# A change to a kernel

A Trainium2 kernel in Tile. Each change is traced through the code before it is run; then its result is given, and at the end why.

## The inputs

The reference program's inputs, by name, type and shape:

~~~text
x: float32 [2708, 256]
adj: float32 [2708, 2708]
L0_gnn_W: float32 [256, 256]
L0_gnn_B: float32 [256]
L0_ffn_Wg: float32 [256, 8]
L0_ffn_bg: float32 [8]
L0_ffn_W1: float32 [8, 256, 1024]
L0_ffn_b1: float32 [8, 1024]
L0_ffn_W2: float32 [8, 1024, 256]
L0_ffn_b2: float32 [8, 256]
L1_gnn_W: float32 [256, 256]
L1_gnn_b: float32 [256]
L1_ffn_W1: float32 [256, 1024]
L1_ffn_b1: float32 [1024]
L1_ffn_Wg: float32 [1024, 8]
L1_ffn_bg: float32 [8]
L1_ffn_Wd: float32 [8, 1024, 256]
L1_ffn_bd: float32 [8, 256]
L2_gnn_W: float32 [256, 256]
L2_gnn_attn_src: float32 [1, 256]
L2_gnn_attn_dst: float32 [1, 256]
L2_ffn_Wr: float32 [256, 8]
L2_ffn_br: float32 [8]
L2_ffn_W1: float32 [8, 256, 512]
L2_ffn_b1: float32 [8, 512]
L2_ffn_W2: float32 [8, 512, 256]
L2_ffn_b2: float32 [8, 256]
L2_ffn_gamma: float32 [256]
L2_ffn_beta: float32 [256]
L3_gnn_W: float32 [256, 256]
L3_gnn_a_l: float32 [4, 64]
L3_gnn_a_r: float32 [4, 64]
L3_ffn_weight: float32 [256, 256]
L3_ffn_bias: float32 [256]
~~~

## The kernel

This version passes the check below. Parts that the changes do not touch are left out, as marked.

~~~python
from contextlib import ExitStack
import concourse.bass as bass
import concourse.tile as tile
from concourse import mybir
from concourse.masks import make_identity
from concourse._compat import with_exitstack
F32 = mybir.dt.float32
U8 = mybir.dt.uint8
I32 = mybir.dt.int32
AF = mybir.ActivationFunctionType
ALU = mybir.AluOpType
AX = mybir.AxisListType
P = 128
N = 2708
# ... lines 15 to 17 left out
NT = (N + P - 1) // P
W = 512
Q = P // 4
FULL, LAST = N // P, N % P
SKIP = Q - LAST
assert 0 < LAST <= Q and FULL == NT - 1
GROUPS = [range(0, 9), range(9, 16), range(16, NT)]
GROUPS1 = [range(0, 8), range(8, 16), range(16, NT)]
GMAX = max(len(q) for q in GROUPS)
CHUNKS = [(c, min(W, N - c)) for c in range(0, N, W)]
EPS = 1e-5
BIG = 1e30
def rows(t):
    return min(P, N - t * P)
# ... lines 32 to 34 left out
def load_tiles(nc, dst, tiles, src, first=0):
    done = []
    full = [t for t in tiles if rows(t) == P]
    if full:
        t0, m = full[0], len(full)
        done.append(nc.sync.dma_start(
            dst[:, t0 - first : t0 - first + m, :],
            src[t0 * P : (t0 + m) * P, :].rearrange("(t p) d -> p t d", p=P)))
    for t in tiles:
        if rows(t) < P:
            done.append(nc.sync.dma_start(dst[: rows(t), t - first, :],
# ... lines 46 to 48 left out
def adj_ffn4(ctx: ExitStack, tc: tile.TileContext, a: dict, out: bass.AP):
    nc = tc.nc
    v, s, g, te = nc.vector, nc.scalar, nc.gpsimd, nc.tensor
    const = ctx.enter_context(tc.tile_pool(name="const", reuse_waits="tile", bufs=1))
# ... lines 53 to 69 left out
    ident = const.tile([P, P], F32, name="ident")
    make_identity(nc, ident)
# ... lines 72 to 79 left out
    fold = const.tile([P, Q], F32, name="fold")
    v.tensor_reduce(fold[:, :, None], ident.rearrange("p (q z) -> p z q", z=Q), AX.X, ALU.add)
# ... lines 82 to 97 left out
    def pin(last=None):
        pinned.append(tc.keep_in_program_order(
# ... lines 100 to 119 left out
    def stats(tiles, src=None, by_log=False):
        G = len(tiles)
# ... lines 122 to 135 left out
    def norm_to(dst, t, i, st):
        v.tensor_scalar(dst, x[: rows(t), t, :], st[0][: rows(t), i, 0:1],
                        st[1][: rows(t), i : i + 1], op0=ALU.subtract, op1=ALU.mult)
    shifts = []
    def shift(st, G):
        nb = small.tile([P, G], F32, name="nb", tag=f"nb{G}", bufs=2)
        i = v.scalar_tensor_tensor(nb, st[0][:, :, 0], -1.0, st[1], op0=ALU.mult, op1=ALU.mult)
        shifts.append(i.ins.name)
        return nb
    def turn_to(xT, xn, r, bank=None):
        p = ps_tmp() if bank is None else bank
        for c in range(DC):
            te.transpose(p[:, c * P : c * P + r], xn[:, c * P : (c + 1) * P], ident[:r, :r])
# ... lines 149 to 167 left out
    def norm_stretch(xT, c0, w, by_log=False):
        own = tiles_of(c0, w)
        st = stats([t for t, _, _ in own], by_log=by_log)
        nb = shift(st, len(own)) if by_log else None
        for i, (t, k, r) in enumerate(own):
            xn = work.tile([P, D], F32, name="xn")[:r]
            if by_log:
                s.activation(xn, x[:r, t, :], AF.Identity, scale=st[1][:r, i : i + 1],
                             bias=nb[:r, i : i + 1])
            else:
                norm_to(xn, t, i, st)
            turn_to(xT[:, :, k : k + r], xn, r)
        return own
    def times(xT, k, r, w_sb, n, bank=None):
        p = ps_tmp() if bank is None else bank
        for c in range(DC):
            te.matmul(p[:r, :n], lhsT=xT[:, c, k : k + r], rhs=w_sb[:, c, :n],
                      start=(c == 0), stop=(c == DC - 1))
        return p[:r, :n]
    def score_columns(wa, n0, vec, nh, col):
        dk = D // nh
        for c in range(DC):
            o = work.tile([P, D], F32, name="o")
            v.tensor_tensor(o, wa[:, c, :n0], vec, ALU.mult)
            v.tensor_reduce(wa[:, c, col : col + nh], o.rearrange("p (h d) -> p h d", h=nh),
                            AX.X, ALU.add)
    def last_sums(p, cols, values, n):
        for j in range(NT):
            r, z = rows(j), j % 4 * Q
            te.matmul(p[z : z + Q, :n], lhsT=cols[:r, j, :], rhs=values(j, r), start=(j < 4),
                      stop=(j >= NT - 4), tile_position=(0, z))
        o = work.tile([P, D + 1], F32, name="last", bufs=1)
        s.copy(o[:, :n], p[:, :n])
        p = ps_tmp()
        te.matmul(p[:LAST, :n], lhsT=fold[:, SKIP:], rhs=o[:, :n], start=True, stop=True)
        return p[:LAST, :n]
    def spread_out(values):
        n = values.shape[1]
        p = ps_tmp()
        for z in range(0, P, Q):
            te.matmul(p[z : z + Q, :n], lhsT=ident[:LAST, :Q], rhs=values[:LAST, :], start=True,
                      stop=True, tile_position=(0, z))
        s.copy(values, p[:, :n])
    def last_rows(dst, parts):
        g.memset(dst, 1.0)
        for q, k, c0, w in parts:
            nc.sync.dma_start(dst[q * Q : q * Q + LAST, k : k + w],
                              a["adjT"][FULL * P :, c0 : c0 + w])
    def last_product(p, q, weights, k, values, stop=True):
        te.matmul(p, lhsT=weights[q * Q : q * Q + LAST, k : k + P],
                  rhs=values[q * Q : q * Q + LAST, : p.shape[1]], start=False, stop=stop,
                  tile_position=(q * Q, 0))
    def by_turns(own):
        return [(n, t, k) for z in range(2) for n, (t, k, _) in enumerate(own) if n % 2 == z]
    def last_columns(dst):
# ... lines 223 to 229 stand in the diff
        c = gt.tile([P, nt, E], F32, name="g_c", tag=f"g_c{nt}")
        v.tensor_tensor(c, vals, mx.to_broadcast([P, nt, E]), ALU.is_ge)
        v.tensor_tensor(c, c, rev.to_broadcast([P, nt, E]), ALU.mult)
        cm = gt.tile([P, nt, 1], F32, name="g_cm", tag=f"g_cm{nt}")
        v.tensor_reduce(cm, c, AX.X, ALU.max)
        oh = gt.tile([P, nt, E], F32, name="g_oh", tag=f"g_oh{nt}")
        v.tensor_tensor(oh, c, cm.to_broadcast([P, nt, E]), ALU.is_equal)
        return oh, mx
    def softmax8(gt, vals, nt):
        mx = gt.tile([P, nt, 1], F32, name="s_mx", tag=f"s_mx{nt}")
        v.tensor_reduce(mx, vals, AX.X, ALU.max)
        e = gt.tile([P, nt, E], F32, name="s_e", tag=f"s_e{nt}")
        v.tensor_tensor(e, vals, mx.to_broadcast([P, nt, E]), ALU.subtract)
        lnexp(e, e, AF.Exp)
        sm = gt.tile([P, nt, 1], F32, name="s_sm", tag=f"s_sm{nt}")
        v.tensor_reduce(sm, e, AX.X, ALU.add)
        v.reciprocal(sm, sm)
        v.tensor_tensor(e, e, sm.to_broadcast([P, nt, E]), ALU.mult)
        return e
    def top2_weights(gt, vals, nt):
        oh1, v1 = first_max(gt, vals, nt)
        rest = gt.tile([P, nt, E], F32, name="g_rest", tag=f"g_rest{nt}")
        v.scalar_tensor_tensor(rest, oh1, -BIG, vals, op0=ALU.mult, op1=ALU.add)
        oh2, v2 = first_max(gt, rest, nt)
        e2 = gt.tile([P, nt, 1], F32, name="g_e2", tag=f"g_e2{nt}")
        v.tensor_tensor(e2, v2, v1, ALU.subtract)
        lnexp(e2, e2, AF.Exp)
        w1 = gt.tile([P, nt, 1], F32, name="g_w1", tag=f"g_w1{nt}")
        v.tensor_scalar(w1, e2, 1.0, None, op0=ALU.add)
        v.reciprocal(w1, w1)
        v.tensor_tensor(e2, e2, w1, ALU.mult)
        return (oh1, w1), (oh2, e2)
    def hidden(hT, xnT, w1, b1, c0, w, HC):
        for f in range(HC):
            p = ps_tmp()
            for c in range(DC):
                te.matmul(p[:, :w], lhsT=w1[:, c, f * P : (f + 1) * P], rhs=xnT[:, c, c0 : c0 + w],
                          start=(c == 0), stop=(c == DC - 1))
            i = s.activation(hT[:, f, :w], p[:, :w], AF.Gelu, bias=b1(f))
        return i
    def running(dst, vec, first):
        v.tensor_tensor_scan(dst, all_ones[:, :E], vec, first, ALU.mult, ALU.add)
    def route(pool, hot, G, first_row, last_rows, known):
        m = pool.tile([P, G + 1, E], F32, name="r_m")
        v.memset(m[:, G, :], 0.0)
        if len(hot) > 1:
            v.tensor_tensor(m[:, :G, :], hot[0], hot[1], ALU.add)
        else:
            v.tensor_copy(m[:, :G, :], hot[0])
        if last_rows < P:
            v.tensor_tensor(m[:, G - 1, :], m[:, G - 1, :], tail_ok.to_broadcast([P, E]), ALU.mult)
# ... lines 281 to 294 left out
        known.append((None, total))
        at = pool.tile([P, G, len(hot)], F32, name="r_at")
        for k, oh in enumerate(hot):
            to = pool.tile([P, G, E], F32, name="r_to")
            v.tensor_tensor(to, oh, pos, ALU.mult)
            v.tensor_reduce(at[:, :, k : k + 1], to, AX.X, ALU.add)
        ix = pool.tile([P, G, len(hot)], I32, name="r_ix")
        v.tensor_copy(ix, at)
        return ix
    def blocks(pool, brief, known, NB, B, name, done=None, full=False):
        M = B // P
        most = (N + B - 1) // B
# ... lines 307 to 310 left out
        for i, (start, held) in enumerate(known[:-1]):
            if was is None:
                v.tensor_tensor(vec[:, 1, :], start, held, ALU.subtract)
# ... lines 314 to 316 left out
            v.tensor_tensor(move, start, held, ALU.subtract)
            v.tensor_tensor(vec[:, 2 * i + 1, :], move, was, ALU.subtract)
            v.tensor_copy(vec[:, 2 * i, :], held)
# ... lines 320 to 326 left out
        v.tensor_tensor(c, rest[:, :, None].to_broadcast([P, E, most]),
                        steps[B, full][:, None, :most].to_broadcast([P, E, most]), ALU.is_gt)
# ... lines 329 to 375 left out
    def scatter(dst, ix, src, bound, group):
        i = g.indirect_dma_start(out=dst, out_offset=bass.IndirectOffsetOnAxis(ap=ix, axis=0),
# ... lines 378 to 381 left out
        scattered.setdefault(group, []).append(i.ins)
# ... lines 383 to 386 left out
    def gather(dst, src, ix, bound, group, past):
        i = g.indirect_dma_start(out=dst, out_offset=None, in_=src,
# ... lines 389 to 394 left out
    def expert_of(item):
        return nc.values_load(item[0][0][0:1, item[1] : item[1] + 1], engines=[mybir.EngineType.SP],
                              min_val=0, max_val=E - 1,
                              skip_runtime_bounds_check_because="at most E - 1 by a minimum")
    class Blocks:
        def __init__(self, pool, given, weights):
            self.pool, self.given = pool, given
            self.weights, self.ahead, self.rows, self.at = weights, [], [], [0, 0]
            self.late = None
            self.ik, self.ok = "taken0", "given0"
        def fetch(self, item):
            self.ahead.append(self.weights(self.at[0], expert_of(item)))
            self.at[0] += 1
        def fetch_rows(self, item):
            (_, ix, _), b, past, src, full = item
            pool, bufs = (self.pool, 2) if self.at[1] % 5 < 2 else (self.late, 3)
            self.at[1] += 1
# ... lines 412 to 416 left out
            self.rows.append(xs)
        def turn(self, pool, xs, after=None):
            xT = pool.tile([P, DC, 2 * P], F32, name="xTs", bufs=2)
            p = pools["psum"].tile([P, W], F32, name="turned", bufs=1)
            for k in range(2):
                for c in range(DC):
                    i = te.transpose(p[:, (c * 2 + k) * P : (c * 2 + k + 1) * P],
                                     xs[:, k, c * P : (c + 1) * P], ident)
# ... lines 425 to 472 left out
    class Units(Blocks):
# ... lines 474 to 481 left out
        def fetch_names(self, item):
# ... lines 483 to 486 left out
            self.named.append((m, src.shape[0]))
        def fetch_rows(self):
# ... lines 489 to 494 left out
            self.rows.append((m, h))
        def turn(self, pool, h):
            hT = pool.tile([P, HC, P], F32, name="hTs", bufs=3)
            for f in range(0, HC, 4):
                p = ps_acc()
                for i in range(4):
                    te.transpose(p[:, i * P : (i + 1) * P], h[:, (f + i) * P : (f + i + 1) * P], ident)
# ... lines 502 to 555 left out
    before = const.tile([P, P], F32, name="before")
    v.memset(before, 1.0)
    g.affine_select(before, before, pattern=[[1, P]], compare_op=ALU.is_gt, fill=0.0, base=0,
# ... lines 559 to 566 left out
    taken = [tc.dram_tile([2 * N, XW], F32, name="taken0"), tc.dram_tile([N, 2], F32, name="taken1")]
    given = [tc.dram_tile([2 * N, D], F32, name="given0"), tc.dram_tile([N, D], F32, name="given1")]
# ... lines 569 to 572 left out
    held = sum(rows(t) for q in GROUPS[:-1] for t in q)
    NA, MOST = 9, (2 * N - E) // (2 * P) + E
    assert NA <= -(-(2 * held - E * (2 * P - 1)) // (2 * P))
    ALWAYS = 15
    with ExitStack() as l0:
        hw = l0.enter_context(tc.tile_pool(name="h0", side="right", reuse_waits="tile", bufs=1))
# ... lines 579 to 592 left out
        gp = gnn.enter_context(tc.tile_pool(name="g0", reuse_waits="tile", bufs=3))
# ... lines 594 to 602 left out
        def send(tiles):
            G = len(tiles)
# ... lines 605 to 614 left out
            for i, t in enumerate(tiles):
# ... lines 616 to 624 left out
                gated.append(made.ins.name)
# ... lines 626 to 631 left out
            for i, t in enumerate(tiles):
                r = rows(t)
                for k in range(2):
                    scatter(taken[0], ix[:r, i, k : k + 1], xr[:r, i, k, :], 2 * N - 1, "taken0")
# ... lines 636 to 664 left out
        for tiles in GROUPS:
            end = tiles is GROUPS[-1]
            own = [(t, (t - tiles[0]) * P, P) for t in tiles if t < FULL]
# ... lines 668 to 672 left out
            for j in range(FULL):
                r = rows(j)
                ad = gp.tile([P, GMAX * P], F32, name="adrow", bufs=5)[:r, :w]
                i = nc.sync.dma_start(ad, a["adjT"][j * P : j * P + r, c0 : c0 + w])
                reads.append(i.ins.name)
                if begin and j % 2 == 0:
                    for t0 in (j,) if j < FULL - 3 else (j, j + 2) if j == FULL - 3 else ():
                        front(t0)
                if begin and j == FULL - 2:
                    spread_out(msg[:, FULL, :])
                if j == (FULL - 2 if begin else 12):
                    cols = [gp.tile([P, GMAX * P], F32, name=name, tag=name, bufs=bufs)[
                        :, : (1 + max(k for _, k in places.values())) * P]
                            for name, bufs in (("adrow", 5), ("y", 3), ("wt", 4))]
                    last_rows(cols[0], [(places[n][0], places[n][1] * P, c0 + n * P,
                                         min(2, len(own) - n) * P) for n in range(0, len(own), 2)])
                    weigh(*cols, P)
                    for n, t, _ in by_turns(own):
                        last_product(acc[n // 2][:, n % 2, :], places[n][0], cols[2],
                                     places[n][1] * P, msg[:, FULL, :], False)
# ... lines 693 to 695 left out
                for p, pair in zip(acc, pairs):
                    for n in pair:
# ... lines 698 to 700 left out
                        te.matmul(p[:q, n - pair[0], :], lhsT=wt[:, k : k + q],
                                  rhs=msg[:r, j, :], start=(j == 0 and n == pair[0]),
                                  stop=(j == FULL - 1 and n == pair[-1]))
                if end and j == 2:
                    cols = [gp.tile([P, GMAX * P], F32, name=name, tag=name, bufs=bufs)[
                        :, : NT * Q].rearrange("p (t c) -> p t c", c=Q)
                            for name, bufs in (("adrow", 5), ("y", 3), ("wt", 4))]
                    last_columns(cols[0])
                    weigh(*cols, P)
                    last = last_sums(acc[-1].rearrange("p k d -> p (k d)"), cols[2],
                                     lambda j, r: msg[:r, j, :], D)
                    v.tensor_tensor(x[:LAST, FULL, :], x[:LAST, FULL, :], last, ALU.add)
                if end and j == NT - 5:
                    past = list(scattered["taken0"])
                    items = [(full, b, past, taken[0][: 2 * held], True) for b in range(NA)]
# ... lines 716 to 719 left out
            for p, pair in zip(acc, pairs):
                if pair[0] == len(own):
                    continue
                t, m, q = own[pair[0]][0], len(pair), own[pair[-1]][2]
                v.tensor_tensor(x[:q, t : t + m, :], x[:q, t : t + m, :], p[:q, :m, :], ALU.add)
            if end:
# ... lines 726 to 729 left out
                    tc.tile_pool(name="c0", side="right", reuse_waits="tile", bufs=1))
                hcs.append(hc)
                own_rows.append(behind_gate.enter_context(
# ... lines 733 to 743 left out
        cs = hp.tile([P, N], F32, name="cs")
        left, read = [], []
        halves = [(j, c0) for j in range(NT) for c0 in (0, N // 2)]
# ... lines 747 to 749 left out
        def beside(b):
            if b == NA + 3:
                left.append(blocks_left(rest[2], MOST))
            while read:
                j, c0, ad = read.pop(0)
                r, sums = rows(j), cs[:, c0 : c0 + N // 2]
# ... lines 756 to 759 left out
            while halves and len(read) < (3 if b < NA else 2):
                j, c0 = halves.pop(0)
                ad = hp.tile([P, N // 2], F32, name="adhalf", bufs=3)
                behind_outputs(nc.sync.dma_start(
                    ad[: rows(j)], a["adjT"][j * P : j * P + rows(j), c0 : c0 + N // 2]))
                read.append((j, c0, ad))
# ... lines 766 to 768 left out
        for q, t0, t1 in ((P, 0, FULL), (LAST, FULL, NT)):
# ... lines 770 to 777 left out
    mp = ctx.enter_context(tc.tile_pool(name="mask", reuse_waits="tile", bufs=1))
    mask = mp.tile([P, NT, N], U8, name="mask")
    diag = mp.tile([P, NT, P], U8, name="diag")
    known = [(None, none)]
    held = sum(rows(t) for q in GROUPS1[:-1] for t in q)
    NA, MOST = 9, (N - E) // P + E + 1
    assert NA <= -(-(held - E * (P - 1)) // P)
    ALWAYS = 15
    with ExitStack() as l1:
# ... lines 787 to 798 left out
        gp = gnn.enter_context(tc.tile_pool(name="g1", reuse_waits="tile", bufs=2))
        wg = gt.tile([P, HC, Q], F32, name="wg", bufs=1)
# ... lines 801 to 806 left out
        def both(tiles):
            for t0 in tiles[::2]:
# ... lines 809 to 812 left out
                for some, r in ([(two, P)] if rows(two[-1]) == P else
                                [(two[:-1], P), (two[-1:], rows(two[-1]))]):
                    if not some:
                        continue
                    xs = x[:r, some[0] : some[-1] + 1, :]
                    for k in range(2):
                        i = v.tensor_tensor(xs, xs, o[:r, some[0] - t0 : some[-1] + 1 - t0,
# ... lines 820 to 825 left out
        def send1(tiles):
            G = len(tiles)
# ... lines 828 to 832 left out
            for i0 in range(0, G, 2):
# ... lines 834 to 843 left out
                for f in range(HC):
                    q = f % 4 * Q
                    te.matmul(p[q : q + Q, :w], lhsT=wg[:, f, :], rhs=hT[:, f, :w],
                              start=(f < 4), stop=(f >= HC - 4), tile_position=(0, q))
# ... lines 848 to 850 left out
                for i, k, r in own:
                    o = p[:r, (i - i0) * E : (i - i0 + 1) * E]
                    te.matmul(o, lhsT=lT[:, k : k + r], rhs=fold[:, :E], start=True, stop=True)
                    v.tensor_tensor(lg[:r, i, :], o, bg[:r], ALU.add)
                for i, k, r in own:
                    t, h = tiles[i], gt.tile([P, HC * P], F32, name="hrow", bufs=2)
                    for f in range(0, HC, 4):
                        p = ps_tmp()
                        for z in range(4):
                            te.transpose(p[:r, z * P : (z + 1) * P], hT[:, f + z, k : k + r], ident)
                        v.tensor_copy(h[:r, f * P : (f + 4) * P], p[:r, :])
                    g.dma_start(hid[t * P : t * P + r, :], h[:r])
            pin()
            probs = softmax8(gt, lg, G)
            sel, best = first_max(gt, probs, G)
            g.tensor_copy(names[:, :, 0:1].bitcast(I32), choice1[:, t0 : t0 + G, :])
            v.tensor_copy(names[:, :, 1:2], best)
            ix = route(gt, (sel,), G, t0 * P, rows(tiles[-1]), known)
            for i, t in enumerate(tiles):
                r = rows(t)
                scatter(taken[1], ix[:r, i, :], names[:r, i, :], N - 1, "taken1")
        psum_pool(sums, 4, 0)
        gsum = sums.enter_context(
            tc.tile_pool(name="gsum", reuse_waits="tile", bufs=1, space=bass.MemoryType.PSUM))
        norm_project(gp, w_l1,
                     lambda t, r, p: s.activation(sup[:r, t, :], p, AF.Copy,
                                                  scale=deg[:r, t : t + 1]), both, True)
        hid = tc.dram_tile([N, HC * P], F32, name="hid")
        work1 = Units(hw, given[1], weights1, hid)
        for tiles in GROUPS1:
            end = tiles is GROUPS1[-1]
            own = [(t, (t - tiles[0]) * P, P) for t in tiles if t < FULL]
            c0, w = tiles[0] * P, own[-1][1] + P
            pairs = banks(tiles)
            acc = [gsum.tile([P, 2, D], F32, name="acc2", bufs=4) for _ in pairs]
            def grow(p, t, m, q):
                o = work.tile([P, 2, D], F32, name="o2", bufs=2)[:q, :m, :]
                v.tensor_tensor(o, p, deg[:q, t : t + m, None].to_broadcast([q, m, D]), ALU.mult)
                v.tensor_tensor(o, o, b_l1[:q, None, :].to_broadcast([q, m, D]), ALU.add)
                v.scalar_tensor_tensor(x[:q, t : t + m, :], o, 0.0, x[:q, t : t + m, :],
                                       op0=ALU.max, op1=ALU.add)
            for j in range(NT):
                r = rows(j)
                if j == FULL:
                    r = P
                    if tiles is GROUPS1[0]:
                        spread_out(sup[:, FULL, :])
                ad = gp.tile([P, 8 * P], F32, name="adrow", tag="adrow", bufs=4)[:r, :w]
                if j < FULL:
                    nc.sync.dma_start(ad, a["adjT"][j * P : j * P + r, c0 : c0 + w])
                else:
                    last_rows(ad, [(q, 0, c0, w) for q in range(P // Q)])
                v.tensor_scalar(mask[:r, j, c0 : c0 + w], ad, 0.0, None, op0=ALU.is_gt)
                for t, k, q in own:
                    if t == j:
                        v.tensor_tensor(ad[:, k : k + r], ad[:, k : k + r], ident[:r, :r], ALU.add)
                        v.tensor_scalar(diag[:r, j, :r], ad[:, k : k + r], 0.0, None, op0=ALU.is_gt)
                if end and j == NT - 5:
                    past = list(scattered["taken1"])
                    work1.begin([(full, b, past, taken[1][:held], True) for b in range(NA)])
                if end and j == 2:
                    cols = gp.tile([P, 8 * P], F32, name="adlast", tag="adrow", bufs=4)[
                        :, : NT * Q].rearrange("p (t c) -> p t c", c=Q)
# ... lines 914 to 923 stand in the diff
                if j == FULL:
                    for n, t, k in by_turns(own):
                        last_product(acc[n // 2][:, n % 2, :], n // 2, ad, k, sup[:, FULL, :],
                                     n == pairs[n // 2][-1])
                    continue
                for p, pair in zip(acc, pairs):
                    for n in pair:
                        if n == len(own):
                            continue
                        _, k, q = own[n]
                        te.matmul(p[:q, n - pair[0], :], lhsT=ad[:, k : k + q],
                                  rhs=sup[:r, j, :], start=(j == 0 and n == pair[0]), stop=False)
            for p, pair in zip(acc, pairs):
                if pair[0] < len(own):
                    t, m = own[pair[0]][0], len(pair)
                    grow(p[:, :m, :], t, m, P)
            if end:
                sums.close()
                gnn.close()
                psum_pool(l1, 3, 3)
                wbs["pool"] = l1.enter_context(
                    tc.tile_pool(name="w1", side="right", reuse_waits="tile", bufs=1))
                hc = l1.enter_context(
                    tc.tile_pool(name="c1", side="right", reuse_waits="tile", bufs=1))
                work1.more()
            send1(tiles)
            if tiles is GROUPS1[-2]:
                full = blocks(hw, gt, known, NA, P, "A", full=True)
        rest = blocks(hw, gt, known, MOST - NA, P, "B", done=full[2])
        gate.close()
        past = list(scattered["taken1"])
        items = [(rest, b, past, taken[1], False) for b in range(ALWAYS)]
        more = [(rest, b, past, taken[1], False) for b in range(ALWAYS, MOST - NA)]
        left = []
        def beside(b):
            if b == NA + 4:
                left.append(blocks_left(rest[2], MOST))
                as_bc = row_bc(work, "L2_gnn_attn_src", D, "elu_e")
                ad_bc = row_bc(work, "L2_gnn_attn_dst", D, "elu_e")
                g.dma_start(w_l2[:, :, :D], a["L2_gnn_WT"].rearrange("(c p) n -> p c n", p=P))
                score_columns(w_l2, D, as_bc, 1, D)
                score_columns(w_l2, D, ad_bc, 1, D + 1)
        work1.run(hc, items, beside)
        work1.run_rest(hc, more, left[0], ALWAYS)
    def elu_add(o, t, q):
        e = work.tile([P, D], F32, name="elu_e")[:q]
        v.tensor_scalar(e, o, 0.0, None, op0=ALU.min)
        lnexp(e, e, AF.Exp)
        v.scalar_tensor_tensor(x[:q, t, :], o, 0.0, x[:q, t, :], op0=ALU.max, op1=ALU.add)
        v.scalar_tensor_tensor(x[:q, t, :], e, -1.0, x[:q, t, :], op0=ALU.add, op1=ALU.add)
    def row_scores(kept, scores, t0, n):
        p = ps_tmp()
        te.transpose(p[:n, :P], scores, ident)
# ... lines 977 to 979 left out
    def row_factor(dst, kept, h, t0, n):
        nc.sync.dma_start(dst.rearrange("p (t c) -> p t c", c=P), kept[t0 : t0 + n, h : h + 1, :]
                          .rearrange("t h c -> h t c").to_broadcast([P, n, P]))
        lnexp(dst, dst, AF.Exp, scale=0.8)
    NH, DK, WIDE = 4, D // 4, 2 * W
    with tc.tile_pool(name="t3", reuse_waits="tile", bufs=1) as t3:
        arena = t3.tile([P, DC * N], F32, name="arena")
# ... lines 987 to 1009 left out
        with tc.tile_pool(name="g2", reuse_waits="tile", bufs=1) as gp:
            hh = gp.tile([P, NT, D + 1], F32, name="hh")
            G = gp.tile([P, NT, 1], F32, name="G")
# ... lines 1013 to 1015 left out
            for tiles in FOURS:
# ... lines 1017 to 1031 left out
                for i, (t, k, r) in enumerate(own):
                    ps.append(times(xT, k, r, w_l2, D + 2, ps_acc()))
# ... lines 1034 to 1041 left out
            spread_out(hh[:, FULL, :])
            spread_out(G[:, FULL, :])
# ... lines 1044 to 1061 left out
            def turned(t, q, summed=None):
# ... lines 1063 to 1068 left out
                for c in range(DC):
                    te.transpose(p[:, c * P : c * P + q], xn[:, c * P : (c + 1) * P], ident[:q, :q])
                    dst, src = xnT[:, c, t * P : t * P + q], p[:, c * P : c * P + q]
                    if summed is None:
                        s.copy(dst, src)
                    else:
                        s.activation(dst, src, AF.Copy, accum_out=xsum[:, c, summed : summed + 1])
# ... lines 1076 to 1081 left out
            v.tensor_scalar(wr, wr, 1.0 / N, None, op0=ALU.mult)
            t0, seen, todo = 0, 0, []
            for n in (5, 5, 5, 4, 2):
# ... lines 1085 to 1088 left out
                for j in range(NT):
                    r = P
                    e = gp.tile([P, 5 * P], F32, name="e", bufs=4)
                    v.scalar_tensor_tensor(e[:r, :w], Rb[:r, c0 : c0 + w], G[:r, j, :],
                                           mask[:r, j, c0 : c0 + w], op0=ALU.max, op1=ALU.mult)
                    for n, ((t, k, q), p) in enumerate(zip(own, acc)):
                        if j == FULL:
                            last_product(p[:, : D + 1], n % 4, e, k, hh[:, FULL, :])
# ... lines 1097 to 1102 left out
                if c0 == 0:
                    score_columns(wa, D, row_bc(work, "L3_gnn_a_r", D, "elu_e"), NH, D)
                    score_columns(wa, D, row_bc(work, "L3_gnn_a_l", D, "elu_e"), NH, D + NH)
                    es = gp.tile([P, NT, Q], F32, name="es")
                    v.tensor_tensor(es[:, :FULL], Rb[:, None, N - Q : N].to_broadcast([P, FULL, Q]),
                                    G[:, :FULL].to_broadcast([P, FULL, Q]), ALU.max)
                    v.tensor_tensor(es[:, :FULL], es[:, :FULL], mask[:, :FULL, N - Q :], ALU.mult)
                    v.scalar_tensor_tensor(es[:LAST, FULL], Rb[:LAST, N - Q : N], G[:LAST, FULL],
                                           mask[:LAST, FULL, N - Q :], op0=ALU.max, op1=ALU.mult)
                    made.append(result(FULL, LAST, last_sums(
                        ps_tmp(), es, lambda j, r: hh[:r, j, :], D + 1)))
                if t0 == FULL:
                    break
                for it in made:
# ... lines 1117 to 1119 left out
                    todo.append(rest)
# ... lines 1121 to 1147 left out
            most = float(-(-N * 5 // (4 * E))) / N
# ... lines 1149 to 1153 left out
            v.tensor_tensor(over[:, :, :E], them, it, ALU.is_gt)
# ... lines 1155 to 1160 left out
            at = gp.tile([P, 2, 1], F32, name="at")
            o = gp.tile([P, 2, E], F32, name="oe")
            v.tensor_tensor(o, picked, count[:, None, :E].to_broadcast([P, 2, E]), ALU.mult)
            v.tensor_reduce(at, o, AX.X, ALU.add)
            ix = tp.tile([P, 2], I32, name="ix")
            v.tensor_copy(ix, at[:, :, 0])
# ... lines 1167 to 1185 left out
        gp = g3.enter_context(tc.tile_pool(name="g3", reuse_waits="tile", bufs=1))
        wh = gp.tile([P, NT, NH, DK + 1], F32, name="wh")
        g.memset(wh[:, NT - 1], 0.0)
        G = gp.tile([P, NT, NH, 1], F32, name="G")
        slow = arena[:, : 4 * WIDE].rearrange("p (b k n) -> p b k n", b=2, k=2)
        dT = arena[:, 4 * WIDE : 4 * WIDE + 2 * W].rearrange("p (b n) -> p b n", b=2)
        stretches = [[(c, W) for c in (c0, c0 + W)] for c0 in range(0, N - WIDE, WIDE)]
        rest = N - len(stretches) * WIDE
        first = (rest // 2 + P - 1) // P * P
        stretches.append([(N - rest, first), (N - rest + first, rest - first)])
        turns = [(halves, pair) for halves in stretches for pair in range(2)]
        def next_rows(m):
            halves, pair = turns[m]
            c0, w = halves[0][0], sum(q for _, q in halves)
            for k in range(2):
                n = (w + P - 1) // P
                row_factor(slow[:, m % 2, k, : n * P], kept3, 2 * pair + k, c0 // P, n)
            return slow[:, m % 2]
        def factors(t0, t1):
            lnexp(G[:, t0:t1, :, 0], wh[:, t0:t1, :, DK], AF.Exp, scale=-0.8)
            lnexp(wh[:, t0:t1, :, DK], wh[:, t0:t1, :, DK], AF.Exp)
        H2 = 512
        H2C = H2 // P
        with tc.tile_pool(name="h2", reuse_waits="tile", bufs=2) as hp:
# ... lines 1210 to 1231 left out
            v.scalar_tensor_tensor(wd[:, 0, :], picked[:, 0, :], wts[:, 0, :], o, op0=ALU.mult,
                                   op1=ALU.add)
            p = ps_tmp()
            te.transpose(p[:E, :P], wd[:, 0, :], ident)
            wT = hp.tile([E, P], F32, name="wT")
            v.tensor_copy(wT, p[:E, :P])
            p = ps_tmp()
            te.matmul(p[:, :D], lhsT=wT, rhs=b2, start=True, stop=True)
            bias = hp.tile([P, D], F32, name="b2w", bufs=1)
            v.tensor_copy(bias, p[:, :D])
            def units(c0, w):
                hT = []
                for k in range(2):
                    h = hp.tile([P, H2C, W], F32, name="hT", bufs=2)
                    i = hidden(h, xnT, w1[:, k], lambda f: b1s[:, k, f : f + 1], c0, w, H2C)
                    hT.append(h)
                return hT, i
            def outputs(own, hT, y):
                for i, (t, q0, r) in enumerate(own):
                    p = ps_acc()
                    for k in range(2):
                        for f in range(H2C):
                            te.matmul(p[:r, :D], lhsT=hT[k][:, f, q0 : q0 + r], rhs=w2[:, k, f, :],
                                      start=(k + f == 0), stop=(k == 1 and f == H2C - 1))
                    v.scalar_tensor_tensor(y[:r, i, :], x[:r, t, :], mrs[:r, t, 1:2], p[:r, :D],
                                           op0=ALU.mult, op1=ALU.add)
                    v.scalar_tensor_tensor(y[:r, i, :], y[:r, i, :], mrs[:r, t, 0:1], bias[:r],
                                           op0=ALU.add, op1=ALU.add)
            def finish(own, y, by_log=False):
                tiles = [t for t, _, _ in own]
                st = stats(tiles, y, by_log)
                nb = shift(st, len(own))
                for i, (t, q0, r) in enumerate(own):
                    o = work.tile([P, D], F32, name="o")[:r]
                    s.activation(o, y[:r, i, :], AF.Identity, scale=st[1][:r, i : i + 1],
                                 bias=nb[:r, i : i + 1])
                    v.tensor_tensor(o, o, gam[:r], ALU.mult)
                    v.tensor_tensor(o, o, bet[:r], ALU.add)
                    v.tensor_tensor(x[:r, t, :], x[:r, t, :], o, ALU.add)
                st = stats(tiles, by_log=by_log)
                nb = shift(st, len(own))
                for i, (t, q0, r) in enumerate(own):
                    s.activation(y[:r, i, :], x[:r, t, :], AF.Identity, scale=st[1][:r, i : i + 1],
                                 bias=nb[:r, i : i + 1])
            def front(own, y, c0, w):
                xT = gp.tile([P, DC, W], F32, name="xT4", bufs=1)
                for i, (t, k, r) in enumerate(own):
                    turn_to(xT[:, :, k : k + r], y[:r, i, :], r)
                sc = gp.tile([P, 4, NH], F32, name="sc", bufs=1)
                g.memset(sc, 0.0)
                for i, (t, k, r) in enumerate(own):
                    p = times(xT, k, r, wa, D + 2 * NH)
# ... lines 1284 to 1289 stand in the diff
            parts = CHUNKS[:-2] + [(CHUNKS[-2][0], 3 * P), (CHUNKS[-2][0] + 3 * P, W + CHUNKS[-1][1] - 3 * P)]
            for c0, w in parts:
                own = tiles_of(c0, w)
                end = c0 + w == N
                hT, i = units(c0, w)
                if end:
                    pin(i.ins.name)
                    ahead = next_rows(0)
                    factors(0, was[0][0][0])
                if was is not None:
                    finish(*was[:2], end)
                y = gp.tile([P, 4, D], F32, name="y", bufs=2)
                outputs(own, hT, y)
                if was is not None:
# ... lines 1304 to 1310 stand in the diff
        sums.close()
        with tc.tile_pool(name="g3e", reuse_waits="tile", bufs=1) as ge, ExitStack() as sums:
            psum_pool(sums, 2, 0)
            wf = mat(ge, "L3_ffn_weightT", D)
            bf = row_bc(ge, "L3_ffn_bias", D, into=b_l1)
            def close(oT, hf, i, t, k, q, end=False):
                p = ps_tmp()
                for pair in range(2):
                    te.transpose(p[:q, pair * P : (pair + 1) * P], oT[:, pair, hf, k : k + q], ident)
                te.transpose(p[:q, D : D + P], dT[:, hf, k : k + q], ident)
                rs = small.tile([P, NH], F32, name="rs4")
                v.reciprocal(rs[:q], p[:q, D : D + P].rearrange("p (h z) -> p h z", z=Q)[:, :, 0])
                o = work.tile([P, D], F32, name="o")[:q]
                if end:
                    v.tensor_tensor(o.rearrange("p (h d) -> p h d", h=NH),
                                    p[:q, :D].rearrange("p (h d) -> p h d", h=NH),
                                    rs[:q, :, None].to_broadcast([q, NH, DK]), ALU.mult)
                for h in range(0 if end else NH):
                    s.activation(o[:, h * DK : (h + 1) * DK], p[:q, h * DK : (h + 1) * DK],
                                 AF.Copy, scale=rs[:q, h : h + 1])
                if not end:
                    elu_add(o, t, q)
                    return
                e = work.tile([P, D], F32, name="elu_e")[:q]
                s.activation(e, o, AF.Relu, scale=-1.0)
                lnexp(e, e, AF.Exp, scale=-1.0)
                v.scalar_tensor_tensor(x[:q, t, :], o, 0.0, x[:q, t, :], op0=ALU.max, op1=ALU.add)
                v.scalar_tensor_tensor(x[:q, t, :], e, -1.0, x[:q, t, :], op0=ALU.add, op1=ALU.add)
            def last(tiles, end=False):
                for g0 in range(0, len(tiles), 4):
                    some = tiles[g0 : g0 + 4]
                    c0 = some[0] * P
                    xT = (ge.tile([P, WIDE], F32, name="e", bufs=7).rearrange(
                        "p (c n) -> p c n", c=DC) if end else
                        gp.tile([P, DC, W], F32, name="xT4", bufs=1))
                    own = norm_stretch(xT, c0, some[-1] * P + rows(some[-1]) - c0, end)
                    for t, k, r in own:
                        if end:
                            g.tensor_tensor(x[:r, t, :], x[:r, t, :], bf[:r], ALU.add)
                    for t, k, r in own:
                        p = times(xT, k, r, wf, D)
                        o = work.tile([P, D], F32, name="o")
                        if not end:
                            v.tensor_tensor(o[:r], p, bf[:r], ALU.add)
                            p = o[:r]
                        v.tensor_tensor(o[:r], p, x[:r, t, :], ALU.add)
                        nc.sync.dma_start(out[t * P : t * P + r, :], o[:r])
            def finish_front():
                own = was[0]
                front(*was)
                factors(own[0][0], own[-1][0] + 1)
            todo = [lambda: finish(*was[:2], True), finish_front]
            for m, (halves, pair) in enumerate(turns):
                c0, w = halves[0][0], sum(q for _, q in halves)
                Rb = ahead
                if m + 1 < len(turns):
                    ahead = next_rows(m + 1)
                num = pools["psum"].tile([P, 2, W], F32, name="num", bufs=2)
# ... lines 1369 to 1375 stand in the diff
                    es = []
                    for k in range(2):
                        e = ge.tile([P, WIDE], F32, name="e", bufs=7)
                        v.scalar_tensor_tensor(e[:r, :w], Rb[:r, k, :w], G[:r, j, 2 * pair + k, :],
                                               mask[:r, j, c0 : c0 + w], op0=ALU.max, op1=ALU.mult)
# ... lines 1381 to 1401 stand in the diff
                if pair == 0:
                    oT = ge.tile([P, 2, 2, W], F32, name="oT", bufs=1)
                for hf, (h0, q) in enumerate(halves):
                    s.copy(oT[:, pair, hf, :q], num[:, hf, :q])
                    z, y = 2 * Q * hf, 2 * Q * pair
                    s.copy(dT[y : y + 2 * Q, hf, :q], den[z : z + 2 * Q, :q])
                if pair == 0:
                    continue
                end = m + 1 == len(turns)
                for hf, (h0, q) in enumerate(halves):
                    for i, (t, k, r) in enumerate(tiles_of(h0, q)):
                        todo.append(lambda oT=oT, hf=hf, i=i, t=t, k=k, r=r, end=end:
                                    close(oT, hf, i, t, k, r, end))
                    if not end:
                        todo.append(lambda h0=h0, q=q: last([t for t, _, _ in tiles_of(h0, q)]))
            pools["spare"] = 0
            for f in todo:
                f()
            for h0, q in turns[-1][0]:
                last([t for t, _, _ in tiles_of(h0, q)], True)
        g3.close()
_AS_THEY_ARE = [
    "x", "L0_gnn_W", "L0_gnn_B", "L0_ffn_Wg", "L0_ffn_bg",
    "L1_gnn_W", "L1_gnn_b", "L1_ffn_W1", "L1_ffn_Wg", "L1_ffn_bg",
    "L2_gnn_attn_src", "L2_gnn_attn_dst", "L2_ffn_Wr", "L2_ffn_br", "L2_ffn_W1", "L2_ffn_W2",
    "L2_ffn_b2", "L2_ffn_gamma", "L2_ffn_beta", "L3_gnn_a_l", "L3_gnn_a_r", "L3_ffn_bias",
]
def kernel(**inputs):
    import numpy as np
    import concourse.bacc as bacc
    from concourse.bass_utils import run_bass_kernel_spmd
    given = {name: np.asarray(z) for name, z in inputs.items()}
    laid = {name: given[name] for name in _AS_THEY_ARE}
    laid["adjT"] = given["adj"].T
    laid["xT"] = given["x"].T
    laid["L2_gnn_WT"] = given["L2_gnn_W"].T
    laid["L3_gnn_WT"] = given["L3_gnn_W"].T
    laid["L3_ffn_weightT"] = given["L3_ffn_weight"].T
    laid["L2_ffn_b1"] = given["L2_ffn_b1"].reshape(E, -1, P).transpose(2, 0, 1)
    def by_partition(w):
        return w.reshape(E, -1, P, w.shape[-1]).transpose(0, 2, 1, 3).reshape(E, P, -1)
    laid["L0_ffn_W1b"] = np.concatenate(
        [by_partition(given["L0_ffn_W1"]), given["L0_ffn_b1"].reshape(E, -1, P).transpose(0, 2, 1)],
        axis=2)
    for name, w, b in (("L0_ffn_W2p", "L0_ffn_W2", "L0_ffn_b2"), ("L1_ffn_Wdp", "L1_ffn_Wd", "L1_ffn_bd")):
        laid[name] = np.concatenate(
            [by_partition(given[w]), np.repeat(given[b][:, None, :], P, axis=1)], axis=2)
    laid["L1_ffn_b1"] = given["L1_ffn_b1"].reshape(-1, P).T
    nc = bacc.Bacc("TRN2", target_bir_lowering=False, num_devices=1)
    arrays, aps = {}, {}
    for name, z in laid.items():
# ... lines 1453 to 1456 left out
    out = nc.dram_tensor("out_0", (N, D), F32, kind="ExternalOutput").ap()
# ... lines 1458 to 1461 left out
~~~

## The check

Each version is built for the chip and then run in the instruction-level simulator with its race detector on. The run must end, and the outputs must be finite and agree with the reference within bounds. A version can fail by a data race, a semaphore race, a deadlock, NaN or inf, wrong values, a read of memory that it has not written, or a refusal by the build. The simulator fills memory that was never written with NaN and refuses most reads of bytes that still belong to an earlier tile. Tile gives a tile its slot at its first write; tiles of one tag take their slots in the order in which the code first writes them, while other ready work may be reordered; a deadlock over slots is found when the kernel is built. The race detector takes semaphore waits and drains, with what follows from them, as order. Queue order serves between TensorE's matmuls and transposes, except in the row-tile case below; on another engine it does not order a compute instruction's write after an earlier compute instruction's read, whatever the distance. It also counts as data races, when nothing orders them, two engines on one PSUM bank and 32-partition quadrant, reads included; two matmuls from different row tiles of one tiling mode into one bank and quadrant; and two Pool instructions in which different Q7 cores both read or both write the same 16 partitions, the cores being counted from each operand's start partition. A wait on an engine's compute instruction covers its earlier compute instructions. Most reads of SBUF or PSUM bytes last written under another tensor's name are refused, padding included.

## Change 1, to the kernel above

~~~diff
--- before.py
+++ after.py
@@ -223,7 +223,8 @@
         v.memset(dst[:, FULL, :], 1.0)
         nc.sync.dma_start(dst[:, :FULL, :], a["adjT"][: FULL * P, N - Q :].rearrange(
             "(t p) c -> p t c", p=P))
-        nc.sync.dma_start(dst[:LAST, FULL, :], a["adjT"][FULL * P :, N - Q :])
+        for z in range(0, P, Q):
+            nc.sync.dma_start(dst[z : z + LAST, FULL, :], a["adjT"][FULL * P :, N - Q :])
     def first_max(gt, vals, nt):
         mx = gt.tile([P, nt, 1], F32, name="g_mx", tag=f"g_mx{nt}")
         v.tensor_reduce(mx, vals, AX.X, ALU.max)
@@ -914,10 +915,10 @@
                     last_columns(cols)
                     v.tensor_scalar(mask[:, :FULL, FULL * P :], cols[:, :FULL, SKIP:], 0.0, None,
                                     op0=ALU.is_gt)
-                    own_cols = cols[:LAST, FULL, SKIP:]
-                    v.tensor_scalar(mask[:LAST, FULL, FULL * P :], own_cols, 0.0, None, op0=ALU.is_gt)
-                    v.tensor_tensor(own_cols, own_cols, ident[:LAST, :LAST], ALU.add)
-                    v.tensor_scalar(diag[:LAST, FULL, :LAST], own_cols, 0.0, None, op0=ALU.is_gt)
+                    own_cols = cols[:, FULL, SKIP:]
+                    v.tensor_scalar(mask[:, FULL, FULL * P :], own_cols, 0.0, None, op0=ALU.is_gt)
+                    v.tensor_tensor(own_cols, own_cols, fold[:, :LAST], ALU.add)
+                    v.tensor_scalar(diag[:, FULL, :LAST], own_cols, 0.0, None, op0=ALU.is_gt)
                     last = last_sums(acc[-1].rearrange("p k d -> p (k d)"), cols,
                                      lambda j, r: sup[:r, j, :], D)
                     grow(last[:, None, :], FULL, 1, LAST)
@@ -1284,6 +1285,8 @@
                     s.copy(wh[:r, t, :, :DK], p[:, :D].rearrange("p (h d) -> p h d", h=NH))
                     s.copy(wh[:r, t, :, DK], p[:, D : D + NH])
                     s.copy(sc[:r, i, :], p[:, D + NH :])
+                if own[-1][0] == FULL:
+                    spread_out(wh[:, FULL].rearrange("p h d -> p (h d)"))
                 n = len(own) * NH
                 row_scores(kept3, sc.rearrange("p t h -> p (t h)")[:, :n], own[0][0] * NH, n)
             was = None
@@ -1304,7 +1307,7 @@
                     front(*was)
                     for t in range(NT) if was[2] == 0 else ():
                         r = rows(t)
-                        g.tensor_copy(mask[:r, t, t * P : t * P + r], diag[:r, t, :r])
+                        g.tensor_copy(mask[:, t, t * P : t * P + r], diag[:, t, :r])
                 if end:
                     factors(was[0][0][0], own[0][0])
                 was = (own, y, c0, w)
@@ -1369,7 +1372,7 @@
                 den = pools["psum"].tile([P, W], F32, name="den", bufs=2)
                 held = []
                 for j in range(NT):
-                    r = rows(j)
+                    r = P
                     if m == 0:
                         v.tensor_tensor(wh[:r, j, :, :DK], wh[:r, j, :, :DK],
                                         wh[:r, j, :, DK : DK + 1].to_broadcast([r, NH, DK]), ALU.mult)
@@ -1381,21 +1384,24 @@
                         es.append(e)
                     for hf, (h0, q) in enumerate(halves):
                         for k, e in enumerate(es):
+                            some, at = ((slice(0, P), None) if j < FULL else
+                                        (slice(hf * Q, hf * Q + LAST), (hf * Q, k * DK)))
                             te.matmul(num[k * DK : (k + 1) * DK, hf, :q],
-                                      lhsT=wh[:r, j, 2 * pair + k, :DK],
-                                      rhs=e[:r, h0 - c0 : h0 - c0 + q],
-                                      start=(j == 0), stop=(j == NT - 1))
-                    held.append((j, r, es))
+                                      lhsT=wh[some, j, 2 * pair + k, :DK],
+                                      rhs=e[some, h0 - c0 : h0 - c0 + q],
+                                      start=(j == 0), stop=(j == NT - 1), tile_position=at)
+                    held.append((j, slice(0, P) if j < FULL else slice(2 * Q, 2 * Q + LAST), es))
                     if j % 2 == 0 and j < NT - 1:
                         continue
-                    for i, ri, es in held:
+                    for i, some, es in held:
                         for hf, (h0, q) in enumerate(halves):
                             for k, e in enumerate(es):
                                 z = Q * (2 * hf + k)
                                 te.matmul(den[z : z + Q, :q],
-                                          lhsT=wh[:ri, i, 2 * pair + k, DK : DK + 1].to_broadcast([ri, Q]),
-                                          rhs=e[:ri, h0 - c0 : h0 - c0 + q],
-                                          start=(i == 0), stop=(i == NT - 1), tile_position=(0, z))
+                                          lhsT=wh[some, i, 2 * pair + k, DK : DK + 1]
+                                          .to_broadcast([some.stop - some.start, Q]),
+                                          rhs=e[some, h0 - c0 : h0 - c0 + q],
+                                          start=(i == 0), stop=(i == NT - 1), tile_position=(some.start, z))
                     held = []
                     if j > 2 and todo:
                         todo.pop(0)()
~~~

### Trace

1. The hunks in order, with N=2708, NT=22, FULL=21, LAST=20, Q=32, SKIP=12.
 - `last_columns`: one DMA of 20 rows becomes four, into partitions 0, 32, 64 and 96 onward of `dst[:, FULL, :]`.
 - Layer 1, `end and j == 2`: the mask, the self-loop addition and diag of the last tile go from 20 partitions to 128, with `fold[:, :LAST]` instead of `ident[:LAST, :LAST]`.
 - `front`: a `spread_out` of `wh[:, FULL]` for the last tile, through one `ps_tmp` bank.
 - The Pool copy diag to mask now covers all partitions.
 - Attention loop: `r = P` always.
 - `num` matmuls at j=21 read partitions hf*32..+20, position `(hf * Q, k * DK)`. `den` matmuls at j=21 read 64..83, position `(64, z)`.

2. DMA bands. z runs 0, 32, 64, 96; the destinations are 0:20, 32:52, 64:84, 96:116. The source `a["adjT"][FULL * P :, N - Q :]` is 20 x 32, which matches each destination. `v.memset(dst[:, FULL, :], 1.0)` writes all 128 partitions first, so rows 20..31 of each band hold 1.0. The memset and DMAs overlap within one tile, and tile dependencies order them. The helper also feeds `weigh(*cols, P)` in layer 0. Does the new content reach a result there? `last_sums` reads `cols[:r, j, :]` with r=20 at j=21, so only band 0 counts, whose bytes are the same as before. The body of `weigh` is not printed; the other bands now carry the same adjacency values as band 0, so no new kind of value enters.

3. `fold` against `ident`. `ident.rearrange("p (q z) -> p z q", z=Q)` has q=4 outer and z=32; the reduction over q gives fold[p, z] = 1 exactly where p % 32 == z. For p<20 and column<20 that equals the identity. In band 1, row 32+i gets its one at column i, the wanted diagonal. Rows 20..31 of a band have their one at columns 20..31, outside `:LAST`. Shapes: `cols[:, FULL, SKIP:]` is [128, 20] and `fold[:, :LAST]` is [128, 20]. Both inputs start at partition 0, so the Vector quadrant hazard in the Trainium skill's Vector engine page does not arise. The following `last_sums` sees the same [:20] values as before.

4. Is mask[:, FULL, :] written on every partition over every column that the attention loop reads? In layer 1, j == FULL sets `r = P`, and `mask[:r, j, c0 : c0 + w]` covers groups 0..7, 8..15 and 16..20, that is columns 0..2687. `last_rows` puts the adjacency rows in four bands over a memset of 1.0. Columns 2688..2707 come from the new full-height write. All 2708 columns exist on all 128 partitions.

5. diag. For j<21, `diag[:r, j, :r]` has r=128; for 21 the new line writes [:, FULL, :20]. The Pool copy for t=21 is [128, 20] on each side, both starting at partition 0, so each core keeps its own 16 partitions. It writes columns 2688..2707 in every band, and the self-loops arrive in the bands too. The printed layer-2 readers precede it and tile dependencies order them. No unwritten byte is read.

6. `spread_out(wh[:, FULL].rearrange(...))`. wh is [128, 22, 4, DK+1]. The turning code packs `D : D + P` beside D in a bank of 512, and `turn` uses four 128-wide blocks for DC x 2, so DC=2, D=256, DK=64, n=260. The slice is contiguous, 260 fp32, within one 2 KiB bank. The matmul `lhsT=ident[:LAST, :Q]`, `rhs=values[:LAST, :]` yields rows z+i = value i for i<20 and 0 for rows 20..31. The four writes share row tile 0 and go to four different quadrants. `s.copy(values, p[:, :n])` then writes all partitions. ScalarE reads PSUM and writes SBUF, which is legal.

7. Is the spread before the exponentials and after the data? In `front`, `s.copy(wh[:r, t, :, :DK], ...)` and the DK column for t=21 come in the preceding loop; the spread follows. Parts end with (2048, 384) and (2432, 276), so the last `own` is tiles 19, 20, 21. Its front runs only from `finish_front`: `front(*was)`, then `factors(19, 22)`. `factors` covers all partitions, so G and the DK column hold the same values in all bands. Padding gives exp(0)=1, which is finite. The earlier `factors(was[0][0][0], own[0][0])` stops before 19.

8. Is this ready when m=0 reaches j=21? `todo.pop(0)()` runs at odd j above 2: j=3 `finish`, j=5 `finish_front`. At j=21 the scaling `wh[:r, j, :, :DK]` by the DK column runs on 128 partitions, once, after both. The bands stay equal. A scaling limited to 20 rows would have left bands 1 and 2 unscaled, but `r = P` stands above `if m == 0`.

9. Space in PSUM at that moment: num 2 x 2 banks, den 2, `psum_pool(sums, 2, 0)` the rest. The spread takes a `ps_tmp` after every `times` result of the tile loop is evacuated, and before `row_scores` asks for its own. No caller-held buffer spans it in `front`, so the rotation of slots closes.

10. The e tile at j=21. `e[:r, :w]` has r=128. Rb comes from `row_factor`, broadcast to P partitions; G and mask are full by steps 4 and 7. The matmul rows of band hf or band 2 therefore hold the same 20 products as rows 0..19.

11. `num` at j=21. For hf=0: lhsT `wh[0:20, 21, 2*pair+k, :64]`, rhs `e[0:20, ...]`, position (0, 0) or (0, 64). For hf=1: rows 32:52, position (32, 0) or (32, 64). Row positions equal the operands' start partitions and column positions equal the output's start 0 or 64, as the Trainium skill's tensor-engine page requires. K=20 fits a 32-row strip and M=64 two column strips at an aligned place. `last_product` already builds (q*32, 0) with K=20 and `last_sums` builds column 32j with K=128; the exact 32 x 64 pairing is not printed elsewhere. The page's row and column groups in 32-strips admit it.

12. Do two row tiles of one mode meet in one bank? num is [P, 2, W] fp32: hf selects the 2 KiB bank. Bank 0 gets only row tile 0, bank 1 only row tile 32 at j=21. The k=0 and k=1 writes take partitions 0..63 and 64..127. All earlier accumulation in those banks is K=128, a different row tiling mode and overlapping rows, so it is not the forbidden pair. start is set at j=0 only, in separate quadrants for k, so the written bits hold.

13. `den`. `held` at j=21 contains 20 and 21, with slices 0:128 and 64:84. At 20: position (0, z), broadcast [128, 32]. At 21: `some.stop - some.start` = 20, position (64, z), z = 0, 32, 64, 96. All four use row tile 64 into the den bank, each in its own quadrant; num's row tiles 0 and 32 go to other banks. Both operands start at 64. Could the name `some` from the num loop leak in? The tuple loop `for i, some, es in held` rebinds it, and `held` stores its own slice.

14. Evacuation `s.copy(oT..., num...)` and `s.copy(dT..., den...)` is unchanged and depends on the last writers. The tensor-engine page states that matmuls end in program order, so the final row-tiled writes and earlier ones are covered. Rotation over two slots places a wait before reuse.

15. Weighing. Bands of mask, diag, wh and G are all written before their first read, and their values agree. The riskiest new access is the hf=1 matmul from row tile 32 into num's bank 1; it closes on `(hf * Q, k * DK)` with hf also choosing the bank. The remaining doubt is the builder's acceptance of the 32 x 64 tile. The forecast is that the version passes.

Verdict before the run: it passes the check (chance of passing: 87 in 100).

### Result

The version passed the check. It also gave the right result on a Trainium2 chip.

## Why change 1 passed

A near version read memory that it had not written, or went out of bounds:

~~~text
RuntimeError: Attempt to read data for sbuf tensor mask_4765 (id: 661) accessed memory that's potentially conflicting with
  - adrow_1370 (line 675, id: 252)
~~~

From that version to this one:

~~~diff
--- before.py
+++ after.py
@@ -224,5 +224,6 @@
         nc.sync.dma_start(dst[:, :FULL, :], a["adjT"][: FULL * P, N - Q :].rearrange(
             "(t p) c -> p t c", p=P))
-        nc.sync.dma_start(dst[:LAST, FULL, :], a["adjT"][FULL * P :, N - Q :])
+        for z in range(0, P, Q):
+            nc.sync.dma_start(dst[z : z + LAST, FULL, :], a["adjT"][FULL * P :, N - Q :])
     def first_max(gt, vals, nt):
         mx = gt.tile([P, nt, 1], F32, name="g_mx", tag=f"g_mx{nt}")
@@ -915,8 +916,8 @@
                     v.tensor_scalar(mask[:, :FULL, FULL * P :], cols[:, :FULL, SKIP:], 0.0, None,
                                     op0=ALU.is_gt)
-                    own_cols = cols[:LAST, FULL, SKIP:]
-                    v.tensor_scalar(mask[:LAST, FULL, FULL * P :], own_cols, 0.0, None, op0=ALU.is_gt)
-                    v.tensor_tensor(own_cols, own_cols, ident[:LAST, :LAST], ALU.add)
-                    v.tensor_scalar(diag[:LAST, FULL, :LAST], own_cols, 0.0, None, op0=ALU.is_gt)
+                    own_cols = cols[:, FULL, SKIP:]
+                    v.tensor_scalar(mask[:, FULL, FULL * P :], own_cols, 0.0, None, op0=ALU.is_gt)
+                    v.tensor_tensor(own_cols, own_cols, fold[:, :LAST], ALU.add)
+                    v.tensor_scalar(diag[:, FULL, :LAST], own_cols, 0.0, None, op0=ALU.is_gt)
                     last = last_sums(acc[-1].rearrange("p k d -> p (k d)"), cols,
                                      lambda j, r: sup[:r, j, :], D)
@@ -1307,5 +1308,5 @@
                     for t in range(NT) if was[2] == 0 else ():
                         r = rows(t)
-                        g.tensor_copy(mask[:r, t, t * P : t * P + r], diag[:r, t, :r])
+                        g.tensor_copy(mask[:, t, t * P : t * P + r], diag[:, t, :r])
                 if end:
                     factors(was[0][0][0], own[0][0])
~~~

The change makes the Vector reads of row tile 21 in the attention loop full height: `r = P` puts `mask[:r, j, c0 : c0 + w]` on 128 partitions. Mask row tile FULL has three writers. In layer 1, the `j == FULL` trips cover all partitions, but only columns 0 to 2687 (groups 0–7, 8–15, 16–20). Columns 2688 to 2707 come in layer 1 only from the `end and j == 2` block, now `v.tensor_scalar(mask[:, FULL, FULL * P :], own_cols, ...)`, and later from the Pool copy of `diag` at t = 21, which is now full height too.

The near version kept `mask[:LAST, ...]` there, and the Pool copy kept `diag[:r, ...]` with r = 20. Partitions 20 to 127 of those columns were never written as mask. The simulator names `mask_4765` against `adrow_1370`, an older tile whose bytes they are. The reader is likely the `scalar_tensor_tensor` of the last stretch (2048 to 2707), since the layer-2 readers stop at column 2687 or at `:LAST`. The deciding rule, no read of bytes last written under another tensor, comes from the check and the message.

The other lines supply values, though the full-height Pool copy also writes these same mask bytes before the attention loop. The four DMAs replace the memset's 1.0 in each band's first 20 rows, `fold[:, :LAST]` has its one at p % 32 == column, and the full-height Pool copy carries the self-loops into each band. Omitting only the DMAs into the bands past the first would likely give finite wrong values (not run).

The trace in hindsight. Step 4 decided it: the `j == FULL` writes end at column 2687 and the new full-height write supplies 2688 to 2707, exactly the bytes missing in the near version. Steps 3 and 5 add the right self-loops. Step 15 ranked the row-tile-32 matmul as riskiest, while the near version broke on the mask. Step 11's open doubt, a tile of 32 rows by 64 columns, is settled by the build and the chip run. Step 2 touched `weigh`, whose body is left out. Step 12's remark that full-height matmuls are not the forbidden pair follows the checker's wording on one tiling mode.

To carry over. When a loop over a short last tile is widened to all partitions, list for each operand every writer by rows and columns; a corner written by a separate block needs the same widening, with the right values in each band that a matmul reads.
